# Routed-row scatter on the GpSimd queue: pacing and semaphore assignment of the indirect DMAs

A Trainium2 kernel in raw Bass, reviewed for correctness before it was run.

## The reference

~~~python
import numpy as np
import jax
import jax.numpy as jnp
def _softmax(x, axis=-1):
    return jax.nn.softmax(x, axis=axis)
def _gelu(x):
    return jax.nn.gelu(x, approximate=True)
def _silu(x):
    return jax.nn.silu(x)
def _sigmoid(x):
    return jax.nn.sigmoid(x)
def _layernorm(x, axis=-1, eps=1e-05):
    m = jnp.mean(x, axis=axis, keepdims=True)
    v = jnp.var(x, axis=axis, keepdims=True)
    return (x - m) / jnp.sqrt(v + eps)
def _scatter_add(tgt, idx, src, axis=0):
    return tgt.at[idx].add(src)
def _segment_sum(src, seg, n):
    return jax.ops.segment_sum(src, seg, n)
kernel_name = 'mk_sandwich_d1_jaxref_r8_e04fa8'
def setup_inputs(seed: int=0):
    np.random.seed(seed)
    _w = jnp.asarray
    def _L0_attn_setup():
        import jax, jax.numpy as jnp
        import numpy as np
        DIM = 256
        HIDDEN = 256
        HEADS = 4
        HD = HIDDEN // HEADS
        EPS = 1e-06
        BATCH = 4
        SEQ = 256
        key = jax.random.key(seed)
        k0, k1, k2, k3 = jax.random.split(key, 4)
        s = 0.02
        x = jax.random.normal(k0, (BATCH, SEQ, DIM), dtype=jnp.float32)
        W_in = jax.random.normal(k1, (HIDDEN, DIM), dtype=jnp.float32) * s
        W_gate = jax.random.normal(k2, (4 * HIDDEN, HIDDEN), dtype=jnp.float32) * s
        b_gate = jnp.zeros((4 * HIDDEN,), dtype=jnp.float32)
        rms_w = jnp.ones((HD,), dtype=jnp.float32)
        W_out = jax.random.normal(k3, (DIM, HIDDEN), dtype=jnp.float32) * s
        return {'x': x, 'W_in': W_in, 'W_gate': W_gate, 'b_gate': b_gate, 'rms_w': rms_w, 'W_out': W_out}
    _L0_attn_in = _L0_attn_setup()
    def _L0_ffn_setup():
        import jax, jax.numpy as jnp
        import numpy as np
        ALPHA = 1.702
        LIMIT = 7.0
        TOP_K = 4
        B, S, H = (1, 128, 256)
        E, D = (16, 256)
        key = jax.random.key(seed)
        ks = jax.random.split(key, 7)
        s = 0.02
        return {'hidden_states': jax.random.normal(ks[0], (B, S, H), dtype=jnp.float32), 'router_weight': jax.random.normal(ks[1], (E, H), dtype=jnp.float32) * s, 'router_bias': jax.random.normal(ks[2], (E,), dtype=jnp.float32) * s, 'gate_up_proj': jax.random.normal(ks[3], (E, H, 2 * D), dtype=jnp.float32) * s, 'gate_up_proj_bias': jax.random.normal(ks[4], (E, 2 * D), dtype=jnp.float32) * s, 'down_proj': jax.random.normal(ks[5], (E, D, H), dtype=jnp.float32) * s, 'down_proj_bias': jax.random.normal(ks[6], (E, H), dtype=jnp.float32) * s}
    _L0_ffn_in = _L0_ffn_setup()
    _d = {'L0_attn_x': _L0_attn_in['x'], 'L0_attn_W_in': _L0_attn_in['W_in'], 'L0_attn_W_gate': _L0_attn_in['W_gate'], 'L0_attn_b_gate': _L0_attn_in['b_gate'], 'L0_attn_rms_w': _L0_attn_in['rms_w'], 'L0_attn_W_out': _L0_attn_in['W_out'], 'L0_ffn_router_weight': _L0_ffn_in['router_weight'], 'L0_ffn_router_bias': _L0_ffn_in['router_bias'], 'L0_ffn_gate_up_proj': _L0_ffn_in['gate_up_proj'], 'L0_ffn_gate_up_proj_bias': _L0_ffn_in['gate_up_proj_bias'], 'L0_ffn_down_proj': _L0_ffn_in['down_proj'], 'L0_ffn_down_proj_bias': _L0_ffn_in['down_proj_bias']}
    _x0 = _d['L0_attn_x']
    _d['L0_attn_x'] = jax.random.normal(jax.random.fold_in(jax.random.key(seed), 1), (16, 256, 256), dtype=_x0.dtype)
    del _x0
    return _d
def reference(L0_attn_x, L0_attn_W_in, L0_attn_W_gate, L0_attn_b_gate, L0_attn_rms_w, L0_attn_W_out, L0_ffn_router_weight, L0_ffn_router_bias, L0_ffn_gate_up_proj, L0_ffn_gate_up_proj_bias, L0_ffn_down_proj, L0_ffn_down_proj_bias):
    def _L0_attn_ref(x, W_in, W_gate, b_gate, rms_w, W_out):
        import jax, jax.numpy as jnp
        import numpy as np
        DIM = 256
        HIDDEN = 256
        HEADS = 4
        HD = HIDDEN // HEADS
        EPS = 1e-06
        BATCH = 4
        SEQ = 256
        B, L, _ = x.shape
        xp = x @ W_in.T
        gates = xp @ W_gate.T + b_gate
        gates = gates.reshape(B, L, HEADS, 4 * HD).transpose(0, 2, 1, 3)
        i_g, f_g, o_g, c_t = jnp.split(gates, 4, axis=-1)
        i_g = jnp.exp(i_g)
        f_g = jax.nn.sigmoid(f_g)
        o_g = jax.nn.sigmoid(o_g)
        c_t = jnp.tanh(c_t)
        tm = lambda a: jnp.moveaxis(a, 2, 0)
        def step(c, g):
            i, f, o, cd = g
            c = f * c + i * cd
            c_norm = c * jax.lax.rsqrt(jnp.mean(c * c, axis=-1, keepdims=True) + EPS) * rms_w
            h = o * jnp.tanh(c_norm)
            return (c, h)
        c0 = jnp.zeros((B, HEADS, HD), dtype=x.dtype)
        _, hs = jax.lax.scan(step, c0, (tm(i_g), tm(f_g), tm(o_g), tm(c_t)))
        h_out = jnp.moveaxis(hs, 0, 1).reshape(B, L, HIDDEN)
        return h_out @ W_out.T
    def _L0_ffn_ref(hidden_states, router_weight, router_bias, gate_up_proj, gate_up_proj_bias, down_proj, down_proj_bias):
        import jax, jax.numpy as jnp
        import numpy as np
        ALPHA = 1.702
        LIMIT = 7.0
        TOP_K = 4
        B, S, H = (1, 128, 256)
        E, D = (16, 256)
        batch, seq, hdim = hidden_states.shape
        x = hidden_states.reshape(-1, hdim)
        T = x.shape[0]
        logits = x @ router_weight.T + router_bias
        top_val, top_idx = jax.lax.top_k(logits, TOP_K)
        top_val = jax.nn.softmax(top_val, axis=-1)
        router_scores = jnp.zeros_like(logits).at[jnp.arange(T)[:, None], top_idx].set(top_val)
        gate_up = jnp.einsum('th,ehd->etd', x, gate_up_proj) + gate_up_proj_bias[:, None, :]
        gate = gate_up[..., ::2]
        up = gate_up[..., 1::2]
        gate = jnp.minimum(gate, LIMIT)
        up = jnp.clip(up, -LIMIT, LIMIT)
        glu = gate * jax.nn.sigmoid(gate * ALPHA)
        out = jnp.einsum('etd,edh->eth', (up + 1.0) * glu, down_proj) + down_proj_bias[:, None, :]
        out = out * router_scores.T[:, :, None]
        out = out.sum(axis=0)
        return out.reshape(batch, seq, hdim)
    x = L0_attn_x
    x = x + _layernorm(_L0_attn_ref(_layernorm(x, axis=-1), L0_attn_W_in, L0_attn_W_gate, L0_attn_b_gate, L0_attn_rms_w, L0_attn_W_out), axis=-1)
    x = x + _layernorm(_L0_ffn_ref(_layernorm(x, axis=-1), L0_ffn_router_weight, L0_ffn_router_bias, L0_ffn_gate_up_proj, L0_ffn_gate_up_proj_bias, L0_ffn_down_proj, L0_ffn_down_proj_bias), axis=-1)
    return x
_drawn_inputs = setup_inputs
def setup_inputs(seed=0):
    import zlib
    import numpy as np
    out = dict(_drawn_inputs(seed))
    spreads = {'L0_attn_b_gate': (0.0, 0.1), 'L0_attn_rms_w': (1.0, 0.2)}
    factors = {}
    for name, (base, spread) in spreads.items():
        noise = np.random.default_rng([zlib.crc32(name.encode()), seed]).standard_normal(out[name].shape)
        drawn = base * np.exp(spread * noise) if base else spread * noise
        out[name] = jnp.asarray(drawn.astype(out[name].dtype))
    for name, factor in factors.items():
        out[name] = (out[name] * factor).astype(out[name].dtype)
    return out
~~~

## The kernel before

This version passed the check below.

Parts that the change does not touch are left out, as marked.

~~~python
import concourse.bass as bass
from concourse import mybir
from contextlib import ExitStack
import numpy as np
P = 128
BATCH, SEQ, DIM = 16, 256, 256
TOKENS = BATCH * SEQ
HEADS, HD = 4, 64
PAIRS = 2
KT = DIM // P
BLK = 512
BT = BLK // P
NBLK = TOKENS // BLK
NTILE = TOKENS // P
GATES = 4 * DIM
CHUNKS = GATES // P
E, TOPK, FF = 16, 4, 256
ROW = DIM + 2 * E
REGION = TOKENS + P
PAD0 = E * REGION
ZROWS = TOKENS * TOPK
TILES = -(-(ZROWS + E * (P - 1)) // P)
UN = 6
TURNS = -(-TILES // UN)
TILES = TURNS * UN
LIMIT, ALPHA = 7.0, 1.702
LN_EPS, RMS_EPS = 1e-5, 1e-6
MAGIC = float(0x5F3759DF)
ZIN = 8
PART = 1024
PARTS_GU, PARTS_DN = E * KT * 2 * FF // PART, E * KT * DIM // PART
PARTS = PARTS_GU + PARTS_DN
LATE = 6
AHEAD = 3
EARLY_SPLIT = 8
X_BITS, A_BITS = 11, 9
PER_TURN = 96
C_IDENT, C_HALF, C_IOTA, C_BASE, C_DEST, C_SEL = 0, 128, 130, 146, 162, 178
C_TILE = C_SEL + 8 * P
C_TRI16 = C_TILE + TILES
C_PAD = C_TRI16 + E
C_DUMP = C_PAD + ROW
C_LEN = C_DUMP + UN
B_TRI, B_ONE, B_PICK = 0, 128, 256
B_LEN = B_PICK + E * P
def constants():
# ... lines 47 to 51 left out
    c[:, C_BASE:C_BASE + E] = np.arange(E) * REGION
    c[:, C_DEST:C_DEST + BT * TOPK] = (TOPK * (P * np.arange(BT)[None, :, None] + p[:, None, None])
                                       + np.arange(TOPK)).reshape(P, -1)
    for j in range(BT):
        for q in range(PAIRS):
# ... lines 57 to 70 left out
class Link:
# ... lines 72 to 83 left out
    def wait(self, count):
        self.eng.wait_ge(self.sem, count)
    def start(self, i, per):
        self.turn, self.per, self.first = i * per, per, self.n
    def stop(self, turns):
        assert self.n - self.first == self.per, (self.n - self.first, self.per)
        self.n, self.turn = self.first + self.per * turns, 0
def build(nc, x, w_in, w_gate, b_gate, rms_w, w_out, w_router, b_router, w_gu, b_gu, w_dn, b_dn,
          cst, cstb, out):
    f32, bf16, f16 = mybir.dt.float32, mybir.dt.bfloat16, mybir.dt.float16
    i32, u32 = mybir.dt.int32, mybir.dt.uint32
    ALU = mybir.AluOpType
    ACT = mybir.ActivationFunctionType
    AX = mybir.AxisListType.X
    ds = bass.ds
    ctx = ExitStack()
    with ctx:
        def sb(name, shape, dt=f32):
            return ctx.enter_context(nc.sbuf_tensor(name, shape, dt))
        def sem(name):
            return ctx.enter_context(nc.semaphore(name))
        routed = nc.dram_tensor("routed", [PAD0 + P, ROW], f32, kind="Internal").ap()
        expert_out = nc.dram_tensor("expert_out", [ZROWS + UN * P, DIM], f32, kind="Internal").ap()
        X = sb("X", [P, NTILE, DIM])
        W = sb("W", [P, (PARTS + AHEAD) * PART])
        K = sb("K", [P, C_LEN])
        KB = sb("KB", [P, B_LEN], bf16)
# ... lines 111 to 118 left out
        PS = ctx.enter_context(nc.psum_tensor("PS", [P, 8, 512], f32))
# ... lines 120 to 146 left out
        junk = cut(PART // 2).bitcast(bf16)
        rows = [cut(BT * ROW).rearrange("p (j d) -> p j d", j=BT) for _ in range(2)]
        at[0] = 0
        xg = [cut(ROW) for _ in range(UN)]
# ... lines 151 to 165 left out
        yz = [cut(BT * DIM).rearrange("p (j d) -> p j d", j=BT) for _ in range(2)]
        zin = [W[:, n * PART:(n + 1) * PART].rearrange("p (k d) -> p k d", k=TOPK) for n in range(ZIN)]
        zs = [W[:, n * PART:(n + 1) * PART].rearrange("p (u k d) -> p u k d", u=2, k=2)
              for n in range(ZIN, ZIN + ZIN // 2)]
        sat = [0]
        def tiny(n, dt=f32, parts=P):
# ... lines 172 to 175 left out
            return v if dt == f32 else v.bitcast(dt)
        bG = tiny(CHUNKS)
        rmsw = tiny(1)
        bR = tiny(E)
# ... lines 180 to 191 left out
        logit = tiny(BT * E).rearrange("p (j s) -> p j s", s=E)
        topf = tiny(BT * TOPK).rearrange("p (j s) -> p j s", s=TOPK)
        wexp = tiny(BT * TOPK).rearrange("p (j s) -> p j s", s=TOPK)
        wsum = tiny(BT)
        dest = tiny(BT * TOPK).rearrange("p (j s) -> p j s", s=TOPK)
        slotf = tiny(BT * TOPK).rearrange("p (j s) -> p j s", s=TOPK)
        slot = [tiny(BT * TOPK, i32) for _ in range(2)]
        nt_col, dl_col, end_col = [tiny(1, parts=E) for _ in range(3)]
        cnt_i = tiny(1, i32, parts=E)
# ... lines 201 to 204 left out
        gu_hi, gu_lo = tiny(1), tiny(1)
        oh = sb("oh", [P, BT, TOPK, E])
        prod = sb("prod", [P, BT, TOPK, E])
        slot_e = sb("slot_e", [P, BT, E])
        chosen = sb("chosen", [P, BT, E], bf16)
# ... lines 210 to 220 left out
        xn_ready, xT_mm, xT_ready = sem("xn_ready"), sem("xT_mm"), sem("xT_ready")
        gate_mm, gate_act, f_ready = sem("gate_mm"), sem("gate_act"), sem("f_ready")
        u_ready = sem("u_ready")
        cell_ready, csq_ready, ms_mm = sem("cell_ready"), sem("csq_ready"), sem("ms_mm")
# ... lines 225 to 231 left out
        slot_ready = sem("slot_ready")
        rows_sent = [sem(f"rows_sent{b}") for b in range(2)]
        rows_free = sem("rows_free")
        v_link = sem("v_link")
# ... lines 236 to 252 left out
        out_v = out.rearrange("(n p) d -> p n d", p=P)
        def steps(eng, step, link=None, per=0):
            for s in range(3):
                step(s, s)
            turns = (NBLK - 4) // 2
            with eng.Fori(0, turns) as i:
                if link:
                    link.start(i, per)
                step(2 * i + 3, 3, i)
                step(2 * i + 4, 4, i)
# ... lines 263 to 266 left out
        def experts(eng, first, n):
# ... lines 268 to 270 left out
            return values
        def tiles(eng, step, link=None, per=0, name=None):
            def run(first, lo, hi, at, i=None):
                known = experts(name, at, min(hi, TILES) - first) if name else None
# ... lines 275 to 282 left out
            with eng.Fori(0, TURNS - 2) as i:
                if link:
                    link.start(i, per)
                run(UN - 1, UN + 2, 2 * UN + 2, UN * i + (UN - 1), i)
            if link:
# ... lines 288 to 297 left out
        def _(sp):
# ... lines 299 to 343 left out
            for b in range(2):
                sp.wait_ge(rows_sent[b], 16 * BT * TOPK * NBLK // 2)
            def load_tile(j, u):
                r = sp.value_load(tab_row[0:1, ds(j, 1)], min_val=0, max_val=PAD0)
# ... lines 348 to 355 left out
            for u in range(UN):
                sp.wait_ge(y_sent[u], 16 * TURNS)
            z_v = expert_out[0:ZROWS, :].rearrange("(n p k) d -> n p k d", p=P, k=TOPK)
            def load_z(n, u):
                sp.dma_start(zin[u], z_v[ds(n, 1), :, :, :].rearrange("n p k d -> (n p) k d")).then_inc(z_in[u], 16)
# ... lines 361 to 368 left out
        def _(pe):
# ... lines 370 to 383 left out
            def gates(t, c, first):
                if first or c >= 2:
                    pe.wait_ge(gate_act, 8 * t + (c - 1))
                for k in range(KT):
                    if c == 0:
# ... lines 389 to 434 left out
            def ranks(t):
                pe.wait_ge(chosen_ready, t + 1)
                pe.wait_ge(before_ready, t + 1)
                R = PS[:, 7, 256:256 + BT * E].rearrange("p (j e) -> p j e", e=E)
# ... lines 439 to 448 left out
            def step(s, s0, i=None):
                new, mid, old = on(s0, 0), on(s0, 1), on(s0, 2)
                for c in range(CHUNKS):
                    if c == CHUNKS - 1 and on(s0, -1):
                        transposes_x(s + 1)
                    if new:
# ... lines 455 to 459 left out
                    if c == 3 and s0 == NBLK:
                        pe.wait_ge(gate_act, 8 * NBLK)
                        peaks(0)
                    if c == 3 and mid:
                        rms_spread(s - 1, s0 > 1)
                    if c == 3 and old:
                        transposes_x2(s - 2, rows[s0 % 2])
                    if c == 4 and old:
                        logits(s - 2, s0 > 2)
# ... lines 469 to 526 left out
            def tile_step(j, uj, i, new, old):
                running = i is not None
                if uj == 0:
                    tile_transposes(0, 0, None)
                if running or j + 1 < TILES:
                    tile_transposes(j + 1, uj + 1, i)
                if uj >= 2 and (running or j - 2 < TILES):
                    act_transposes(j - 2, uj - 2)
                if uj >= 3:
                    down(j - 3, uj - 3, old)
                if running or j < TILES:
                    gate_up(j, uj, new)
            tiles(pe, tile_step, name=mybir.EngineType.PE)
# ... lines 540 to 563 left out
        def _(act):
# ... lines 565 to 574 left out
            def gate_chunk(t, c, s0):
# ... lines 576 to 583 left out
                nc.scalar.activation((g_c, g_i, g_f, g_o[s0 % 2])[kind][:, q, :], PS[:, 2 + c % 2, :],
                                     ACT.Exp if kind == 1 else ACT.Tanh, bias=bG[:, c:c + 1],
                                     scale=1.0 if kind < 2 else 0.5).then_inc(gate_act, 1)
                if c == 5:
                    act.wait_ge(gate_act, 8 * t + 6)
                    copy(g_f, g_f, bias=0.5, scale=0.5).then_inc(f_ready, 1)
            def norm_x(t):
                for j in range(BT):
                    n = ds(BT * t + j, 1)
                    last = nc.scalar.activation(xn[:, j, :], X[:, n, :].rearrange("p n d -> p (n d)"), ACT.Identity,
                                                bias=mr1[:, n], scale=r1[:, n])
                last.then_inc(xn_ready, 1)
            def norm_x1(t, par):
                act.wait_ge(r3_ready, t + 1)
                act.wait_ge(rows_free, t + 1)
                for j in range(BT):
                    last = nc.scalar.activation(rows[par][:, j, 0:DIM],
                                                X[:, ds(BT * t + j, 1), :].rearrange("p n d -> p (n d)"),
                                                ACT.Identity, bias=mr3[:, j:j + 1], scale=rs[:, j:j + 1])
                last.then_inc(x2_ready, 1)
            def square(t, par, later):
                act.wait_ge(cell_ready, t + 1)
                if later:
                    act.wait_ge(ms_mm, t)
                nc.scalar.activation(csq, cell[par], ACT.Square).then_inc(csq_ready, 1)
            def rms_row(t):
                act.wait_ge(rT_mm, t + 1)
                copy(rT, PS[0:BT * HEADS, 6, P:2 * P]).then_inc(rT_ready, 1)
            def tanh_c(t):
                act.wait_ge(cn_ready, t + 1)
                nc.scalar.activation(cn, cn, ACT.Tanh, scale=rmsw).then_inc(tanh_ready, 1)
            def norm_y(t):
                act.wait_ge(r2_ready, t + 1)
                for j in range(BT):
                    last = nc.scalar.activation(yn[:, j, :], PS[:, 4 + j // 2, (j % 2) * DIM:(j % 2 + 1) * DIM],
                                                ACT.Identity, bias=mr2[:, j:j + 1], scale=r2[:, j:j + 1])
                last.then_inc(yn_ready, 1)
            def evac_x2(t):
                for k in range(KT):
                    act.wait_ge(x2T_mm, 2 * t + (k + 1))
                    copy(x2T[:, k, :], PS[:, k, :]).then_inc(x2T_ready, 1)
            def weights_exp(t):
                act.wait_ge(wdiff, t + 1)
                nc.scalar.activation(wexp, wexp, ACT.Exp).then_inc(wexp_ready, 1)
            def squares(c):
                act.wait_ge(squared, c + 1)
                nc.scalar.activation(junk, source(c), ACT.Square, accum_out=ssq[:, ds(c, 1)]).then_inc(squared, 1)
            def high(c, down):
                act.wait_ge(low_done, c + 1)
                hi, lo = halves(c, down)
                nc.scalar.activation(hi, source(c).rearrange("p (e x) -> p e x", e=2 if down else 1), ACT.Copy,
                                     scale=w_scale[down]).then_inc(high_done, 1)
            def step(s, s0, i=None):
                new, mid, old = on(s0, 0), on(s0, 1), on(s0, 2)
                if s0 == NBLK + 1:
                    act.wait_ge(s_late, 16 * (LATE - 2) // 2)
                    for c in range(PARTS - LATE, PARTS - 2):
                        squares(c)
                for c in range(CHUNKS):
                    if c == 4 and old:
                        evac_x2(s - 2)
                    if c == 4 and mid:
                        tanh_c(s - 1)
                    if c == 0 and mid:
                        square(s - 1, (s0 - 1) % 2, s0 > 1)
                    if c == CHUNKS - 1 and s0 == NBLK:
                        act.wait_ge(scale_ready, 1)
                        for part in range(4):
                            high(part, 0)
                    if c == CHUNKS - 1 and mid:
                        norm_y(s - 1)
                    if c == CHUNKS - 1 and on(s0, -1):
                        act.wait_ge(gate_mm, 8 * s + 8)
                        evac_x(s + 1)
                    if new:
                        gate_chunk(s, c, s0)
                    if c == 1 and on(s0, -1):
                        if s0 < 2:
                            act.wait_ge(r1_ready, s0 + 2)
                        norm_x(s + 1)
                    if c == 3 and mid:
                        rms_row(s - 1)
                    if c == 3 and old:
                        norm_x1(s - 2, s0 % 2)
                    if c == 4 and s0 == NBLK + 1:
                        for part in (4, 5):
                            high(part, 0)
                    if c == 5 and old:
                        weights_exp(s - 2)
                    if c == 5 and s0 == NBLK + 1:
                        for part in range(6, EARLY_SPLIT):
                            high(part, 0)
                    if i is not None and c == 4:
                        if s0 == 3:
                            act.wait_ge(s_moe, 16 * (1 + (PARTS - LATE) // 2))
                        for n in range(4):
                            squares(4 * s + (n - 12))
                if s0 == NBLK - 1:
                    for c in range(PARTS_GU, PARTS - LATE):
                        squares(c)
            act.wait_ge(r1_ready, 1)
            norm_x(0)
            evac_x(0)
            act.wait_ge(half_b, 1)
            steps(act, step)
            act.wait_ge(s_last, 16)
            for c in range(PARTS - 2, PARTS):
                squares(c)
            with act.Fori(0, (PARTS_GU - EARLY_SPLIT) // 4) as i:
                for n in range(EARLY_SPLIT, EARLY_SPLIT + 4):
                    high(4 * i + n, 0)
            act.wait_ge(scale_ready, 2)
            with act.Fori(0, PARTS_DN // 4) as i:
                for n in range(PARTS_GU, PARTS_GU + 4):
                    high(4 * i + n, 1)
            def evac_tile(j, uj):
                act.wait_ge(tr_mm, j + 1)
                copy(xh[uj % 2], PS[:, uj % 2, 0:DIM].rearrange("p (k t) -> p k t", k=KT),
                     scale=float(2 ** X_BITS)).then_inc(xh_ready, 1)
            def tile_step(j, uj, i=None):
                running = i is not None
                if uj == 0:
                    evac_tile(0, 0)
                if running or j + 1 < TILES:
                    evac_tile(j + 1, uj + 1)
                if uj >= 1 and (running or j - 1 < TILES):
                    act.wait_ge(gate_ready, j)
                    nc.scalar.activation(sg[(uj + 1) % 2], gate[(uj + 1) % 2], ACT.Tanh, scale=ALPHA / 2).then_inc(sg_ready, 1)
                if uj >= 2 and (running or j - 2 < TILES):
                    act.wait_ge(aT_mm, j - 1)
                    copy(ah[uj % 2], PS[:, 4 + uj % 2, 0:FF].rearrange("p (k t) -> p k t", k=KT),
                         scale=act_scale).then_inc(ah_ready, 1)
                if uj >= 3:
                    u = (uj - 3) % UN
                    act.wait_ge(dst_ready, j - 2)
                    if uj - 3 >= UN:
                        turn = (uj - 3) // UN
                        act.wait_ge(y_sent[u], 16 * i + 16 * turn if running else 16 * turn)
                    act.wait_ge(y2_mm, j - 2)
                    copy(yb[u], PS[:, 6 + (uj + 1) % 2, 0:DIM], scale=wgt[u]).then_inc(y2_ready, 1)
            tiles(act, tile_step)
            def store(g):
                act.wait_ge(yo_ready, g + 1)
                act.dma_start(out_v[:, ds(BT * g, BT), :], X[:, ds(BT * g, BT), :]).then_inc(out_sent, 16)
            def stage_weights(g, b):
                copy(ws[b], Wd[:, ds(BT * g, BT), :]).then_inc(ws_ready, 1)
            def evac_weights(g, b):
                act.wait_ge(sT_mm, g + 1)
                copy(sT[b], PS[0:E, b, :]).then_inc(sT_ready, 1)
            for g in range(2):
                stage_weights(g, g)
            for g in range(NBLK + 2):
                b = g % 2
                if g < NBLK:
                    evac_weights(g, b)
                if g + 2 < NBLK:
                    stage_weights(g + 2, b)
                if g >= 2:
                    act.wait_ge(rz_ready, g - 1)
                    for u in range(BT):
                        last = nc.scalar.activation(
                            yz[b][:, u, :], PS[:, 2 + 2 * b + u // 2, (u % 2) * DIM:(u % 2 + 1) * DIM],
                            ACT.Identity, bias=mr2[:, u:u + 1], scale=r2[:, u:u + 1])
                    last.then_inc(yz_ready, 1)
                if g >= 3:
                    store(g - 3)
            store(NBLK - 1)
        @block.gpsimd
        def _(pool):
            def wait(s, n):
                pool.wait_ge(s, n)
                if not isinstance(n, int):
                    pool.nop(nofuse=True)
            def scatter(t):
                b = t % 2
                pool.wait_ge(slot_ready, t + 1)
                for jk in range(BT * TOPK):
                    if t + 4 < NBLK and jk % 3 == 0:
                        pool.wait_ge(gate_act, CHUNKS * (t + 3) + 5 + jk // 3)
                    idx = slot[b][:, jk:jk + 1].bitcast(u32)
                    pool.indirect_dma_start(routed, bass.IndirectOffsetOnAxis(ap=idx, axis=0),
                                            rows[b][:, jk // TOPK, :], None).then_inc(rows_sent[b], 16)
                pool.wait_ge(rows_sent[b], 16 * BT * TOPK * (t // 2 + 1))
                pool.sem_inc(rows_free, 1)
            for t in range(NBLK):
                scatter(t)
            pool.wait_ge(tab_ready, 1)
            def tile_step(j, uj, i, e, _):
                running = i is not None
                if uj >= 2 and (running or j - 2 < TILES):
                    u = (uj - 2) % UN
                    wait(y2_ready, j + 1)
                    pool.indirect_dma_start(expert_out, bass.IndirectOffsetOnAxis(ap=dst[u], axis=0),
                                            yb[u], None).then_inc(y_sent[u], 16)
                if running or j < TILES:
                    u = uj % UN
                    turn = uj // UN
                    if turn:
                        wait(y_sent[u], 16 * i + 16 * turn if running else 16 * turn)
                    wait(xg_in[u], 16 * i + (16 + 16 * turn) if running else 16 + 16 * turn)
                    pool.tensor_copy(wraw[u], xg[u][:, ds(e + (DIM + E), 1)])
                    pool.tensor_copy(dstf[u], xg[u][:, ds(e + DIM, 1)]).then_inc(dst_copied, 1)
                    wait(dst_copied, j + 1)
                    pool.tensor_scalar(wgt[u], wraw[u], y_inv, None, ALU.mult)
                    pool.tensor_scalar(dst[u], dstf[u], K[:, C_DUMP + u:C_DUMP + u + 1], None,
                                       ALU.min).then_inc(dst_ready, 1)
            pool.wait_ge(scale_ready, 2)
            pool.wait_ge(bias_done, 1)
            tiles(pool, tile_step, name=mybir.EngineType.Pool)
            def pair_sums(n, u, i):
                wait(z_in[u], 16 * i + 16)
                if u % 2 == 0:
                    wait(zz_free, (ZIN // 2) * i + (u // 2 + 1))
                pool.tensor_tensor(zs[u // 2][:, u % 2], zin[u][:, 0:2, :], zin[u][:, 2:4, :], ALU.add).then_inc(zs_ready, 1)
            with pool.Fori(0, NTILE // ZIN) as i:
                for u in range(ZIN):
                    pair_sums(ZIN * i + u, u, i)
        @block.vector
        def _(dve):
            v = nc.vector
            L = Link(dve, v_link)
            def newton(w, o, last=None):
                a, b, y, s = na[:, 0:w], nb_[:, 0:w], ny[:, 0:w], nv[:, 0:w]
                L(v.tensor_scalar(a.bitcast(i32), s.bitcast(i32), 1, None, ALU.logical_shift_right))
                L(v.tensor_scalar(y.bitcast(i32), a.bitcast(i32), -1.0, MAGIC, ALU.mult, ALU.add))
                for n in range(3):
                    L(v.tensor_tensor(a, y, y, ALU.mult))
                    L(v.scalar_tensor_tensor(b, a, -0.5, s, ALU.mult, ALU.mult))
                    (last if last and n == 2 else L)(
                        v.scalar_tensor_tensor(y if n < 2 else o, b, 1.5, y, ALU.add, ALU.mult))
            v.memset(before[:, :], 0.0).then_inc(before_ready, 1)
            def stats_x(place):
                for j in range(BT):
                    last = v.bn_stats(st2[:, j, :], X[:, ds(place + j, 1), :].rearrange("p n d -> p (n d)"))
                L(last, True)
                for j in range(BT):
                    last = v.bn_aggr(mv2[:, j, :], st2[:, j, :])
                L(last)
                L(v.tensor_copy(mv1[:, ds(place, BT), :], mv2))
            def norms_x(lo, hi):
                L(v.tensor_scalar(nv[:, 0:hi - lo], mv1[:, lo:hi, 1], LN_EPS, None, ALU.add))
                newton(hi - lo, r1[:, lo:hi])
                v.scalar_tensor_tensor(mr1[:, lo:hi], mv1[:, lo:hi, 0], -1.0, r1[:, lo:hi], ALU.mult,
                                       ALU.mult).then_inc(r1_ready, 1)
            dve.wait_ge(s_x[0], 16)
            stats_x(0)
            norms_x(0, BT)
            dve.wait_ge(s_w, 16 * 5)
            v.tensor_scalar(bG[:, 4:8], bG[:, 4:8], 0.5, None, ALU.mult).then_inc(half_b, 1)
            dve.wait_ge(s_const, 32)
            v.tensor_copy(KB[:, :], KBf).then_inc(kb_ready, 1)
            L(v.tensor_copy(dest, K[:, C_DEST:C_DEST + BT * TOPK].rearrange("p (j k) -> p j k", k=TOPK)))
            dve.wait_ge(s_x[1], 16)
            stats_x(BT)
            norms_x(BT, 2 * BT)
            with dve.Fori(1, NBLK // 2) as i:
                L.start(i - 1, 6)
                for b in range(2):
                    dve.wait_ge(s_x[b], 16 * i + 16)
                    dve.nop(nofuse=True)
                    stats_x(2 * BT * i + BT * b)
            L.stop(NBLK // 2 - 1)
            def scan(t, par):
                dve.wait_ge(gate_act, 8 * t + 4)
                L(v.tensor_tensor(g_i, g_i, g_c, ALU.mult))
                dve.sem_inc(u_ready, 1)
                dve.wait_ge(f_ready, t + 1)
                for q in range(PAIRS):
                    for b in range(BLK // SEQ):
                        w = slice(b * SEQ, (b + 1) * SEQ)
                        last = v.tensor_tensor_scan(cell[par][:, q, w], g_f[:, q, w], g_i[:, q, w], 0.0,
                                                    ALU.mult, ALU.add)
                last.then_inc(cell_ready, 1)
            def stats(src, mv, eps):
                dve.nop(nofuse=True)
                for j in range(BT):
                    last = v.bn_stats(st2[:, j, :], src(j))
                L(last, True)
                for j in range(BT):
                    last = v.bn_aggr(mv[:, j, :], st2[:, j, :])
                L(last)
                L(v.tensor_scalar(nv[:, 0:BT], mv[:, :, 1], eps, None, ALU.add))
            def residual(t):
                Xb = X[:, ds(BT * t, BT), :]
                dve.wait_ge(yn_ready, t + 1)
                L(v.tensor_tensor(Xb, Xb, yn, ALU.add))
                stats(lambda j: X[:, ds(BT * t + j, 1), :].rearrange("p n d -> p (n d)"), mv3, LN_EPS)
            def block_norms(t, mid, old):
                if not old:
                    L(v.memset(nv[:, 0:BT], 1.0))
                if mid:
                    dve.wait_ge(ms_mm, t + 1)
                    L(v.tensor_scalar(nv[:, BT:BT + BT * HEADS], PS[:, 6, 0:BT * HEADS], 1.0 / HD, RMS_EPS,
                                      ALU.mult, ALU.add))
                    def done(ins):
                        ins.then_inc(rms_ready, 1)
                        dve.wait_ge(rms_ready, t + 1)
                    newton(BT + BT * HEADS, rs, done)
                else:
                    newton(BT, rs[:, 0:BT])
                if old:
                    v.scalar_tensor_tensor(mr3, mv3[:, :, 0], -1.0, rs[:, 0:BT], ALU.mult, ALU.mult).then_inc(r3_ready, 1)
            def y_stats(t):
                dve.wait_ge(y_mm, t + 1)
                stats(lambda j: PS[:, 4 + j // 2, (j % 2) * DIM:(j % 2 + 1) * DIM], mv2, 4 * LN_EPS)
            def y_norm(done=r2_ready):
                a, b, y, x = na[:, 0:BT], nb_[:, 0:BT], ny[:, 0:BT], nv[:, 0:BT]
                n = L.send(v.tensor_scalar(a.bitcast(i32), x.bitcast(i32), 1, None, ALU.logical_shift_right))
                yield
                L.wait(n)
                n = L.send(v.tensor_scalar(y.bitcast(i32), a.bitcast(i32), -1.0, MAGIC, ALU.mult, ALU.add))
                for turn in range(3):
                    yield
                    L.wait(n)
                    n = L.send(v.tensor_tensor(a, y, y, ALU.mult))
                    yield
                    L.wait(n)
                    n = L.send(v.scalar_tensor_tensor(b, a, -0.5, x, ALU.mult, ALU.mult))
                    yield
                    L.wait(n)
                    n = L.send(v.scalar_tensor_tensor(r2 if turn == 2 else y, b, 1.5, y, ALU.add, ALU.mult))
                yield
                L.wait(n)
                v.scalar_tensor_tensor(mr2, mv2[:, :, 0], -1.0, r2, ALU.mult, ALU.mult).then_inc(done, 1)
            def scale_cell(t, par):
                dve.wait_ge(rb_mm, t + 1)
                v.tensor_tensor(cn, cell[par], PS[:, 4:6, :], ALU.mult).then_inc(cn_ready, 1)
            def hidden(t, par):
                dve.wait_ge(tanh_ready, t + 1)
                v.scalar_tensor_tensor(hT, g_o[par], 1.0, cn, ALU.add, ALU.mult).then_inc(h_ready, 1)
            JK = [P, BT, TOPK, E]
            def choose(t, par):
                dve.wait_ge(log_mm, t + 1)
                L(v.tensor_tensor(logit, PS[:, 7, 0:BT * E].rearrange("p (j e) -> p j e", e=E),
                                  bR.unsqueeze(1).to_broadcast([P, BT, E]), ALU.add), True)
                for j in range(BT):
                    last = v.max(top[:, j, :], logit[:, j, :])
                L(last, True)
                for j in range(BT):
                    last = v.max_index(topi[:, j, :], top[:, j, :], logit[:, j, :])
                L(last)
                v.tensor_tensor(wexp, top[:, :, 0:TOPK], top[:, :, 0:1].to_broadcast([P, BT, TOPK]),
                                ALU.subtract).then_inc(wdiff, 1)
                L(v.tensor_copy(topf, topi[:, :, 0:TOPK]))
                L(v.tensor_tensor(oh[:, :, :, :], K[:, C_IOTA:C_IOTA + E].unsqueeze(1).unsqueeze(1).to_broadcast(JK),
                                  topf.unsqueeze(3).to_broadcast(JK), ALU.is_equal))
                with nc.allow_low_precision("counts up to four are exact in bfloat16"):
                    v.tensor_reduce(chosen[:, :, :], oh[:, :, :, :].rearrange("p j k e -> p j e k"), AX,
                                    ALU.add).then_inc(chosen_ready, 1)
            def row_tails(t, par):
                def product(src):
                    return L.send(v.tensor_tensor(prod[:, :, :, :], oh[:, :, :, :], src.unsqueeze(3).to_broadcast(JK),
                                                  ALU.mult))
                def total(o):
                    return L.send(v.tensor_reduce(o, prod[:, :, :, :].rearrange("p j k e -> p j e k"), AX, ALU.add))
                Wb = Wd[:, ds(BT * t, BT), :]
                n = product(dest)
                dve.wait_ge(wexp_ready, t + 1)
                m = L.send(v.tensor_reduce(wsum, wexp, AX, ALU.add))
                yield
                L.wait(m)
                total(rows[par][:, :, DIM:DIM + E])
                m = L.send(v.reciprocal(wsum, wsum))
                yield
                L.wait(m)
                L.send(v.tensor_scalar(dest, dest, float(TOPK * BLK), None, ALU.add))
                n = L.send(v.tensor_tensor(wexp, wexp, wsum.unsqueeze(2).to_broadcast([P, BT, TOPK]), ALU.mult))
                yield
                L.wait(n)
# ... lines 953 to 957 left out
                L.wait(n)
                n = L.send(v.tensor_scalar(rows[par][:, :, DIM + E:ROW], Wb, 0.5, None, ALU.mult))
                yield
                L.wait(n)
            def slots(t, par):
# ... lines 963 to 967 left out
                L(v.tensor_reduce(slotf, prod[:, :, :, :], AX, ALU.add))
                v.tensor_copy(slot[par].rearrange("p (j k) -> p j k", k=TOPK), slotf).then_inc(slot_ready, 1)
                L(v.tensor_reduce(mstep[:, :], chosen[:, :, :].rearrange("p j e -> p e j"), AX, ALU.add))
                v.tensor_tensor(before[:, :], before[:, :], mstep[:, :], ALU.add).then_inc(before_ready, 1)
# ... lines 972 to 1016 left out
            def step(s, s0, i=None):
# ... lines 1018 to 1023 left out
                if old:
                    residual(s - 2)
                if mid or old:
                    block_norms(s - 1, mid, old)
                if on(s0, 3):
# ... lines 1029 to 1089 left out
            def tile_step(j, uj, i=None):
                running = i is not None
                b = uj % 2
                if uj == 0:
                    x_low(0, 0)
                    x_low(1, 1)
                if running or j < TILES:
                    dve.wait_ge(gu_mm, j + 1)
                    v.tensor_scalar(gate[b], PS[:, 2 + b, 0:FF], gu_inv, LIMIT, ALU.mult, ALU.min).then_inc(gate_ready, 1)
                    L.send(v.tensor_scalar(up[b], PS[:, 2 + b, FF:2 * FF], gu_hi, gu_lo, ALU.min, ALU.max))
                if running or j + 2 < TILES:
                    x_low(j + 2, uj + 2)
                if running or j < TILES:
                    dve.wait_ge(sg_ready, j + 1)
                    L(v.scalar_tensor_tensor(glu[b], sg[b], 1.0, gate[b], ALU.add, ALU.mult))
                    v.scalar_tensor_tensor(act_[b], up[b], gu_one, glu[b], ALU.add, ALU.mult).then_inc(act_ready, 1)
                if uj >= 1 and (running or j - 1 < TILES):
                    a_low(j - 1, uj - 1)
            tiles(dve, tile_step, L, 2 * UN)
# ... lines 1109 to 1143 left out
def kernel(**inputs):
# ... lines 1145 to 1150 left out
    wg = a["L0_attn_W_gate"].reshape(PAIRS, 2, 4, HD, DIM)[:, :, order].transpose(2, 0, 1, 3, 4).reshape(GATES, DIM)
    bg = a["L0_attn_b_gate"].reshape(PAIRS, 2, 4, HD)[:, :, order].transpose(2, 0, 1, 3).reshape(CHUNKS, P)
    gu = a["L0_ffn_gate_up_proj"].reshape(E, KT, P, FF, 2).transpose(2, 0, 1, 4, 3)
    dn = a["L0_ffn_down_proj"].reshape(E, KT, P, DIM).transpose(2, 0, 1, 3)
    cst, cstb = constants()
    arrays = {
# ... lines 1157 to 1160 left out
        "rms_w": np.ascontiguousarray(np.tile(a["L0_attn_rms_w"], 2).reshape(P, 1)),
# ... lines 1162 to 1173 left out
    args = [nc.dram_tensor(n, v.shape, f32, kind="ExternalInput").ap() for n, v in arrays.items()]
    out = nc.dram_tensor("out", [TOKENS, DIM], f32, kind="ExternalOutput").ap()
# ... lines 1176 to 1179 left out
~~~

## The change

The scatter that sends each block's normalised token rows to the expert regions in DRAM used to be paced by the gate activations of a later block. It now paces itself. The sixteen indirect DMAs of a block alternate between two lanes, each with its own semaphore, and a lane issues its next DMA only once its previous one has landed. At most two scatters are therefore in flight, and a block's buffer is released once both lanes reach their full count.

~~~diff
--- before.py
+++ after.py
@@ -755,16 +755,19 @@
                 if not isinstance(n, int):
                     pool.nop(nofuse=True)
             def scatter(t):
                 b = t % 2
+                per = BT * TOPK // 2
                 pool.wait_ge(slot_ready, t + 1)
                 for jk in range(BT * TOPK):
-                    if t + 4 < NBLK and jk % 3 == 0:
-                        pool.wait_ge(gate_act, CHUNKS * (t + 3) + 5 + jk // 3)
+                    lane = jk % 2
+                    if t or jk >= 2:
+                        pool.wait_ge(rows_sent[lane], 16 * (per * t + jk // 2))
                     idx = slot[b][:, jk:jk + 1].bitcast(u32)
                     pool.indirect_dma_start(routed, bass.IndirectOffsetOnAxis(ap=idx, axis=0),
-                                            rows[b][:, jk // TOPK, :], None).then_inc(rows_sent[b], 16)
-                pool.wait_ge(rows_sent[b], 16 * BT * TOPK * (t // 2 + 1))
+                                            rows[b][:, jk // TOPK, :], None).then_inc(rows_sent[lane], 16)
+                for lane in range(2):
+                    pool.wait_ge(rows_sent[lane], 16 * per * (t + 1))
                 pool.sem_inc(rows_free, 1)
             for t in range(NBLK):
                 scatter(t)
             pool.wait_ge(tab_ready, 1)
~~~

## The check

The check is the build for the chip, then a run in the instruction-level simulator with its race detector on. The run must end, and the outputs must be finite and agree with the reference within bounds. The ways it can end:

A. it passes
B. a data race: two accesses to the same memory (SBUF, PSUM or DRAM) that nothing orders, a PSUM bank conflict among them
C. a semaphore race: a wait that different increments can meet, or an increment or clear that is not ordered with a wait and can change what the wait sees
D. deadlock or hang: instructions wait on each other for ever, whether the build finds the cycle, the simulator stops, or the run times out
E. NaN or inf turns up in an output or on the way
F. wrong values: finite, but they differ from the reference by more than the check allows
G. a read of memory that was never written or still holds another tile's data, or an access out of bounds
H. the build refuses the kernel: no space, an operand or instruction that the hardware rules do not allow, or a check of the builder such as low-precision accumulation
I. the chip stops the program with an error

## The review, before the run

**Constants.** `BT = 4`, `TOPK = 4` and `NBLK = 8`, so a block issues 16 DMAs. `per = BT * TOPK // 2` is 8 per lane.

**Counts inside `scatter`.** Before DMA `jk` of block `t`, its lane has been given `8*t + jk//2` DMAs. The code waits for `16 * (per * t + jk // 2)`, which is their full total.
- At t=0, `jk` 0 and 1 skip the wait because nothing precedes them. `jk` 2 and 3 wait for 16, and `jk` 14 and 15 wait for 112.
- At t=1, `jk` 0 waits for 128, which the previous block's closing wait already reached.
- No wait asks for more than has been issued, so the queue cannot block on itself.

**Can a wait be met by the wrong increments?** The Trainium skill's page "DMA: Bandwidth & Descriptors" warns that two DMAs in flight on one semaphore can fill each other's count. Here a lane has at most one DMA in flight. The threshold equals the sum of everything issued on that semaphore, so only full completion satisfies it. The old code had up to sixteen in flight per semaphore and waited only for the total. The new form is stricter.

**Closing wait and `rows_free`.** Both lanes are waited to `16 * per * (t + 1)`, that is 128·(t+1), before `pool.sem_inc(rows_free, 1)`. This covers all 16 DMAs of block `t`, whichever lane carried them. Waiting on lane 0 only would have released the buffer early, and the loop `for lane in range(2)` closes that.

**The other reader of `rows_sent`.** SP waits `16 * BT * TOPK * NBLK // 2` = 1024 on each semaphore before loading expert tiles. The old total was 4 blocks × 16 × 16 = 1024 per parity. The new total is 8 blocks × 8 × 16 = 1024 per lane. The unchanged wait still means that every scatter has landed, so the `routed` reads stay ordered.

**`rows[b]` reuse.** ACT writes it in `norm_x1` after `act.wait_ge(rows_free, t + 1)`. DVE's `row_tails` follows through `x2_ready`, the PE transposes and `log_mm`. The increment protocol for `rows_free` is unchanged at one per block. Its initial credits lie in lines not shown, and the earlier passing version needed the same ones.

**`slot[b]` reuse.** The DVE overwrite for block t+2 lies downstream of `norm_x1(t+2)`, which needs `rows_free` from scatter `t`. The DMAs have finished with the indices by then.

**Removed `gate_act` waits.** This is the place that deserves the least trust, since pacing can hide an ordering.
- They existed only while `t + 4 < NBLK`, so for t = 0 to 3. Blocks 4 to 7 already scattered on `slot_ready` alone, with the same buffers and producers, and passed.
- The data dependence is carried by `pool.wait_ge(slot_ready, t + 1)`. DVE signals it after the index copy, and `row_tails` ends with `L.wait(n)`, so its writes have completed by the time `slots` runs, provided `slots` follows it as the step structure suggests.
- `gate_act` comes from ACT, and the ordering of DVE's tail writes does not rest on it.
- Later Pool work takes its own waits on `tab_ready`, `scale_ready` and `bias_done`.

**Deadlock.** Pool now waits only for `slot_ready` and for its own issued DMAs. One dependency on ACT is gone and none is added. Throttling can delay `rows_free`, but cannot close a cycle.

**DRAM writes.** Two scatters may still overlap in flight. They target distinct slots, as before, with less concurrency than the sixteen that were allowed earlier.

**Build.** The waits are integer immediates, consecutive `wait_ge` calls already occur elsewhere, and no new semaphore or memory is used. `b` still selects the buffer and `lane` only the semaphore. Payload, indices and layouts are identical, so the numerics do not change.

**Remaining doubt.** A hidden line that used `rows_sent[par]` with the per-parity meaning would break. None is visible, and buffer reuse goes through `rows_free`. The last scatter also finishes later than before, which matters only to an unordered access that timing had concealed.

Chances: A 0.93, B 0.025, C 0.02, D 0.01, E 0.002, F 0.005, G 0.004, H 0.003, I 0.001.

Forecast: A

## The result

The version passed the check. It also gave the right result on a Trainium2 chip.

## An earlier try

An earlier version of this change failed with a semaphore race:

~~~text
SemaphoreRace: Pool (I-4228) waits for semaphore $153 rows_sent0 >= 16, which can be met by Pool (I-4222) (incremented it to 16) and also by Pool (I-4225) (incremented it to 32): on hardware the wait may pass after either.
~~~

From that version to this one:

~~~diff
--- before.py
+++ after.py
@@ -21,19 +21,18 @@
 ZROWS = TOKENS * TOPK
 TILES = -(-(ZROWS + E * (P - 1)) // P)
 UN = 6
 TURNS = -(-TILES // UN)
 TILES = TURNS * UN
 LIMIT, ALPHA = 7.0, 1.702
 LN_EPS, RMS_EPS = 1e-5, 1e-6
 MAGIC = float(0x5F3759DF)
 ZIN = 8
-IN_FLIGHT = 2
 PART = 1024
 PARTS_GU, PARTS_DN = E * KT * 2 * FF // PART, E * KT * DIM // PART
 PARTS = PARTS_GU + PARTS_DN
 LATE = 6
 AHEAD = 3
 EARLY_SPLIT = 8
 X_BITS, A_BITS = 11, 9
 PER_TURN = 96
 C_IDENT, C_HALF, C_IOTA, C_BASE, C_DEST, C_SEL = 0, 128, 130, 146, 162, 178
@@ -751,26 +750,29 @@
             store(NBLK - 1)
         @block.gpsimd
         def _(pool):
             def wait(s, n):
                 pool.wait_ge(s, n)
                 if not isinstance(n, int):
                     pool.nop(nofuse=True)
             def scatter(t):
                 b = t % 2
+                per = BT * TOPK // 2
                 pool.wait_ge(slot_ready, t + 1)
                 for jk in range(BT * TOPK):
-                    if jk >= IN_FLIGHT:
-                        pool.wait_ge(rows_sent[b], 16 * (BT * TOPK * (t // 2) + jk - IN_FLIGHT + 1))
+                    lane = jk % 2
+                    if t or jk >= 2:
+                        pool.wait_ge(rows_sent[lane], 16 * (per * t + jk // 2))
                     idx = slot[b][:, jk:jk + 1].bitcast(u32)
                     pool.indirect_dma_start(routed, bass.IndirectOffsetOnAxis(ap=idx, axis=0),
-                                            rows[b][:, jk // TOPK, :], None).then_inc(rows_sent[b], 16)
-                pool.wait_ge(rows_sent[b], 16 * BT * TOPK * (t // 2 + 1))
+                                            rows[b][:, jk // TOPK, :], None).then_inc(rows_sent[lane], 16)
+                for lane in range(2):
+                    pool.wait_ge(rows_sent[lane], 16 * per * (t + 1))
                 pool.sem_inc(rows_free, 1)
             for t in range(NBLK):
                 scatter(t)
             pool.wait_ge(tab_ready, 1)
             def tile_step(j, uj, i, e, _):
                 running = i is not None
                 if uj >= 2 and (running or j - 2 < TILES):
                     u = (uj - 2) % UN
                     wait(y2_ready, j + 1)
~~~

## Why

What changed is how Pool paces the sixteen indirect DMAs of a block and which semaphore each one increments. The payload, indices and buffers are the same as in the version that passed.

**Per-lane waits.** The riskiest line is `pool.wait_ge(rows_sent[lane], 16 * (per * t + jk // 2))`.
- With `BT = 4` and `TOPK = 4`, `per` is 8. Before DMA `jk` of block `t`, lane `jk % 2` has been given exactly `8*t + jk//2` DMAs. The threshold is their full sum, and nothing else visible increments `rows_sent`.
- At t=0 the waits run from 16 (`jk` 2 and 3) to 112 (`jk` 14 and 15). At t=1, `jk` 0 and 1 wait for 128, which the closing waits of t=0 already required.
- A lane therefore never has two DMAs in flight while one of these waits is pending, and only the last DMA issued on it can complete the sum.

**What the earlier try decides.** That version paced with one semaphore per block parity and two DMAs in flight: `16 * (BT * TOPK * (t // 2) + jk - IN_FLIGHT + 1)`.
- The value 16 on `rows_sent0` comes up only at t=0, `jk` 2. By then `jk` 0 and 1 have both been issued on that semaphore.
- The tool said that the wait "can be met by Pool (I-4222) (incremented it to 16) and also by Pool (I-4225) (incremented it to 32)". A value of 16 did not say which of the two had landed.
- Both versions aim at two scatters in flight. The decisive difference is one semaphore per in-flight slot, with each wait at the full count issued. A lane wait lowered by 16 would allow two in flight on a lane and bring the same shape back (not run).

**Release of the buffer.** The closing loop waits for both lanes at `16 * per * (t + 1)` before `pool.sem_inc(rows_free, 1)`. Every DMA that reads `rows[b]` and `slot[b]` has then landed. Closing on lane 0 only could leave a DMA of lane 1 reading `rows[b]` after Pool gave it up (not run).

**The unchanged reader.** SP waits for `16 * BT * TOPK * NBLK // 2` on each semaphore, which is 1024.
- Before, four blocks of one parity gave 4 × 16 × 16 = 1024.
- Now eight blocks give 8 × 8 × 16 = 1024 per lane.
- The totals agree because both schemes split the 128 DMAs in half. Three lanes, or an uneven split, would have left some semaphore short of 1024, so that SP would wait for ever (not run).

**The removed pacing.** The `gate_act` waits held only while `t + 4 < NBLK`, that is for blocks 0 to 3. Blocks 4 to 7 already started on `slot_ready` alone in the version that passed. The indices are ordered by `pool.wait_ge(slot_ready, t + 1)`, which stays.

**Progress.** Pool now waits for `slot_ready` and for DMAs it has already issued. No wait asks for more than has been issued, so the queue cannot block on itself.

**Not settled.** The earlier try had also dropped the `gate_act` waits, but only one race is printed for it, so it says nothing about other accesses. The setup of `rows_free` and the order of `row_tails` and `slots` inside a DVE step are in lines left out. That they hold is known from the passing run, not from the lines. No timing is shown, so whether the new pacing is faster is open.

## On a chip

The version also gave the right result on a Trainium2 chip. The Trainium skill's page "DMA: Bandwidth & Descriptors" says that a DMA's completion count is made up of separate increments from up to 16 engines, so partial counts of two DMAs in flight on one semaphore can mix; a wait for the full sum issued on a lane does not depend on how they do. One correct run does not cover every timing, and no chip run of the earlier try is shown.

## The review in hindsight

The forecast was right. The deciding step was under "Can a wait be met by the wrong increments?": "The threshold equals the sum of everything issued on that semaphore, so only full completion satisfies it." That is exactly the property the earlier try lacked, and the review checked it with numbers at t=0 and t=1. It also recomputed the 1024 for SP's untouched wait, another place where moving from parity to lane could have gone wrong.

Two steps are weaker than they read. The reuse of `slot[b]` is said to be safe because `norm_x1(t+2)` "needs `rows_free` from scatter `t`". ACT waits there for t+3, and Pool has given t+1 after scatter `t`, so the claim needs at most two initial credits. The review said that the credits lie in lines not shown, but did not give the number on which its argument rests.

"The last scatter also finishes later than before" is stated as fact. Blocks 4 to 7 do gain throttling, but no timing is shown.

## What to carry to other kernels

When DMAs are paced with a bounded number in flight, give each in-flight slot its own semaphore and wait for the full sum issued on it. With two DMAs in flight on one semaphore, a threshold below that sum can be met by a different DMA, as the earlier try showed and as the Trainium skill's page "DMA: Bandwidth & Descriptors" warns. When increments move from one semaphore split to another, recompute every wait the change did not touch, such as a final total on another engine. Close all lanes before releasing the buffer they read.
